# A change to a kernel

A Trainium2 kernel in Tile for eight cores. Each change is traced through the code before it is run; then its result is given, and at the end why.

## The inputs

From the reference program:

~~~python
kernel_name = 'mk_macaron_d1_jaxref_r8_3406a5'
~~~

The reference program's inputs, by name, type and shape, before any split over the cores:

~~~text
L0_attn_x: bfloat16 [4, 512, 128]
L0_attn_Wq: bfloat16 [128, 1024]
L0_attn_Wk: bfloat16 [128, 1024]
L0_attn_Wv: bfloat16 [128, 1024]
L0_attn_Wo: bfloat16 [1024, 128]
L0_ffn_router_w: bfloat16 [128, 8]
L0_ffn_w1: bfloat16 [8, 128, 128]
L0_ffn_w2: bfloat16 [8, 128, 128]
L0_ffn_shared_gate_up: bfloat16 [128, 256]
L0_ffn_shared_down: bfloat16 [128, 128]
L0_ffn_shared_gate_w: bfloat16 [128, 1]
~~~

## The kernel

This version passes the check below.

~~~python
import concourse.bass as bass
import concourse.tile as tile
from concourse import mybir
from concourse.masks import make_identity
F32 = mybir.dt.float32
BF = mybir.dt.bfloat16
H = mybir.dt.float16
ALU = mybir.AluOpType
ACT = mybir.ActivationFunctionType
AX = mybir.AxisListType
BIG = 1.0e30
def input_shard_spec():
    return {"L0_attn_x": (("core_a", "core_b"), None, None)}
def kernel(tc, ins, outs):
    nc = tc.nc
    out = outs[0]
    x_d = ins["L0_attn_x"]
    with (
        tc.tile_pool(name="const", bufs=1) as cp,
        tc.tile_pool(name="work", bufs=2) as wp,
        tc.tile_pool(name="psum", bufs=1, space=bass.MemoryType.PSUM) as pp,
    ):
        pid = nc.partition_id()
        half = pid & 1
        x_sb = cp.tile([128, 4, 128], BF, name="x_sb")
        nc.sync.dma_start(out=x_sb[:], in_=x_d[0].rearrange("(p t) d -> p t d", p=128))
        rw = cp.tile([128, 9], BF, name="rw")
        nc.scalar.dma_start(out=rw[:, 0:8], in_=ins["L0_ffn_router_w"][:, :])
        nc.scalar.dma_start(out=rw[:, 8:9], in_=ins["L0_ffn_shared_gate_w"][:, :])
        w1 = cp.tile([128, 8, 128], BF, name="w1")
        nc.sync.dma_start(out=w1[:], in_=ins["L0_ffn_w1"].rearrange("e d f -> d e f"))
        sgu = cp.tile([128, 256], BF, name="sgu")
        nc.sync.dma_start(out=sgu[:], in_=ins["L0_ffn_shared_gate_up"][:, :])
        w2 = cp.tile([128, 8, 128], BF, name="w2")
        nc.sync.dma_start(out=w2[:], in_=ins["L0_ffn_w2"].rearrange("e f d -> f e d"))
        sd = cp.tile([128, 128], BF, name="sd")
        nc.sync.dma_start(out=sd[:], in_=ins["L0_ffn_shared_down"][:, :])
        wq = cp.tile([128, 1024], BF, name="wq")
        nc.sync.dma_start(out=wq[:], in_=ins["L0_attn_Wq"][:, :])
        wk = cp.tile([128, 1024], BF, name="wk")
        nc.sync.dma_start(out=wk[:], in_=ins["L0_attn_Wk"][:, :])
        wv = cp.tile([128, 1024], BF, name="wv")
        nc.sync.dma_start(out=wv[:], in_=ins["L0_attn_Wv"][:, :])
        wo = cp.tile([128, 8, 128], BF, name="wo")
        nc.sync.dma_start(out=wo[:], in_=ins["L0_attn_Wo"].rearrange("(p r) n -> r p n", r=128))
        nc.scalar.preload_act_table_set("natural_log_exp_and_others")
        ident = cp.tile([128, 128], H, name="ident")
        make_identity(nc, ident[:])
        ind8 = cp.tile([128, 8], H, name="ind8")
        ind8f = cp.tile([128, 8], F32, name="ind8f")
        nc.vector.tensor_reduce(out=ind8f[:], in_=ident[:].rearrange("p (j i) -> p j i", i=16), axis=AX.X, op=ALU.add)
        nc.vector.tensor_copy(ind8[:], ind8f[:])
        indP = cp.tile([128, 8, 16], H, name="indP")
        nc.gpsimd.memset(indP[:], 0.0)
        for r0 in (0, 64):
            nc.gpsimd.tensor_copy(indP[r0:r0 + 8], ident[r0:r0 + 8, r0:r0 + 8].unsqueeze(2).to_broadcast([8, 8, 16]))
        NG = 32
        rst = cp.tile([128, NG], F32, name="rst")
        nc.vector.memset(rst[:], 0.0)
        nc.vector.memset(rst[:].rearrange("p (a j) -> p a j", j=8)[:, :, 0:1], -BIG)
        gns, dds = [], []
        for k in range(3):
            gn = cp.tile([128, 2, 2, 64], H, name=f"gn{k}")
            nc.gpsimd.memset(gn[:], 0.0)
            gns.append(gn)
            dd = cp.tile([128, 2, 4, 8], F32, name=f"dd{k}")
            nc.gpsimd.memset(dd[:, 0], -BIG)
            nc.gpsimd.memset(dd[:, 1], 0.0)
            dds.append(dd)
        msk = cp.tile([128, NG], F32, name="msk")
        nc.gpsimd.memset(msk[:], 1.0)
        nc.gpsimd.memset(msk[:].rearrange("p (a j) -> p a j", j=8)[:, :, 7:8], 0.0)
        last = {}
        def after(a, b):
            tc.add_manual_dep(a.ins, b.ins.name, mybir.DependencyInfo(mybir.DependencyClass.NoSync, mybir.DependencyReason.DATA), reason="order")
        def load_set(name):
            i = nc.scalar.preload_act_table_set(name)
            if "act" in last:
                after(i, last["act"])
            last["set"] = i
        def act(*a, **k):
            i = nc.scalar.activation(*a, **k)
            if "set" in last:
                after(i, last["set"])
            last["act"] = i
            return i
        def layernorm(xin, T, nm):
            st = wp.tile([128, T, 6], F32, name=f"st_{nm}")
            mv = wp.tile([128, T, 2], F32, name=f"mv_{nm}")
            for t in range(T):
                nc.vector.bn_stats(out=st[:, t, :], in_=xin[:, t, :])
            for t in range(T):
                nc.vector.bn_aggr(out=mv[:, t, :], in_=st[:, t, :])
            rs = wp.tile([128, T], F32, name=f"rs_{nm}")
            ve = wp.tile([128, T], F32, name=f"ve_{nm}")
            nc.vector.tensor_scalar(out=ve[:], in0=mv[:, :, 1], scalar1=1e-5, scalar2=None, op0=ALU.add)
            act(rs[:], ve[:], ACT.Ln)
            act(rs[:], rs[:], ACT.Exp, scale=-0.5)
            if nm != "b":
                load_set("silu_and_others")
            xn = wp.tile([128, T, 128], H, name=f"xn_{nm}")
            for t in range(T):
                nc.vector.tensor_scalar(out=xn[:, t, :], in0=xin[:, t, :], scalar1=mv[:, t, 0:1], scalar2=rs[:, t:t + 1], op0=ALU.subtract, op1=ALU.mult)
            ps = pp.tile([128, T * 128], H, name=f"tp_{nm}", tag="m")
            for t in range(T):
                nc.tensor.transpose(ps[:, t * 128:(t + 1) * 128], xn[:, t, :], ident[:])
            xnT = wp.tile([128, T * 128], H, name=f"xnT_{nm}")
            nc.vector.tensor_copy(xnT[:], ps[:])
            return xnT
        def ffn(xnT, T, nm):
            n = T * 128
            lgp = pp.tile([128, T, 9], F32, name=f"lg_{nm}", tag="m")
            for t in range(T):
                nc.tensor.matmul(lgp[:, t, :], lhsT=xnT[:, t * 128:(t + 1) * 128], rhs=rw[:], start=True, stop=True)
            L = wp.tile([128, T, 9], F32, name=f"L_{nm}")
            nc.vector.tensor_copy(L[:], lgp[:])
            m8 = wp.tile([128, T, 8], F32, name=f"m8_{nm}")
            for t in range(T):
                nc.vector.max(out=m8[:, t, :], in_=L[:, t, 0:8])
            ex = wp.tile([128, T, 8], F32, name=f"ex_{nm}")
            nc.vector.tensor_tensor(out=ex[:], in0=L[:, :, 0:8], in1=m8[:, :, 0:1].to_broadcast([128, T, 8]), op=ALU.subtract)
            th = wp.tile([128, T, 9], F32, name=f"th_{nm}")
            act(th[:, :, 0:8], ex[:], ACT.Tanh, scale=0.5)
            act(th[:, :, 8:9], L[:, :, 8:9], ACT.Tanh, scale=0.5)
            dn = wp.tile([128, T, 8], F32, name=f"dn_{nm}")
            nc.vector.tensor_scalar(out=dn[:], in0=th[:, :, 0:8], scalar1=-1.0, scalar2=1.0, op0=ALU.mult, op1=ALU.add)
            nc.vector.reciprocal(dn[:], dn[:])
            nc.vector.scalar_tensor_tensor(out=ex[:], in0=th[:, :, 0:8], scalar=1.0, in1=dn[:], op0=ALU.add, op1=ALU.mult)
            den = wp.tile([128, T, 1], F32, name=f"den_{nm}")
            nc.vector.tensor_reduce(out=den[:], in_=ex[:], axis=AX.X, op=ALU.add)
            nc.vector.tensor_scalar(out=den[:], in0=den[:], scalar1=2.0, scalar2=None, op0=ALU.mult)
            rec = wp.tile([128, T, 1], F32, name=f"rec_{nm}")
            nc.vector.reciprocal(rec[:], den[:])
            mk = wp.tile([128, T, 8], F32, name=f"mk_{nm}")
            nc.vector.tensor_tensor(out=mk[:], in0=L[:, :, 0:8], in1=m8[:, :, 1:2].to_broadcast([128, T, 8]), op=ALU.is_ge)
            nc.vector.tensor_tensor(out=mk[:], in0=mk[:], in1=rec[:, :, 0:1].to_broadcast([128, T, 8]), op=ALU.mult)
            cw = wp.tile([128, T, 9], H, name=f"cw_{nm}")
            nc.vector.tensor_tensor(out=cw[:, :, 0:8], in0=ex[:], in1=mk[:], op=ALU.mult)
            nc.vector.tensor_scalar(out=cw[:, :, 8:9], in0=th[:, :, 8:9], scalar1=0.25, scalar2=0.25, op0=ALU.mult, op1=ALU.add)
            ec = 1024 // n
            y = pp.tile([128, T, 128], F32, name=f"y_{nm}", tag="o")
            def cbt(es):
                cb = pp.tile([128, len(es), n], H, name=f"cb_{nm}", tag="S", bufs=2)
                for i, e in enumerate(es):
                    for t in range(T):
                        nc.tensor.transpose(cb[:, i, t * 128:(t + 1) * 128], cw[:, t, e:e + 1].to_broadcast([128, 128]), ident[:])
                return cb
            def down(hc, es):
                for i, e in enumerate(es):
                    for t in range(T):
                        nc.tensor.matmul(y[:, t, :], lhsT=hc[:, i, t * 128:(t + 1) * 128], rhs=(w2[:, e, :] if e < 8 else sd[:]), start=(e == 0 and t == 0), stop=(e == 8), skip_group_check=True)
            for e0 in range(0, 8, ec):
                es = list(range(e0, e0 + ec))
                h = pp.tile([128, ec, n], F32, name=f"h_{nm}", tag="ST", bufs=2)
                for i, e in enumerate(es):
                    nc.tensor.matmul(h[:, i, :], lhsT=w1[:, e, :], rhs=xnT[:], start=True, stop=True)
                s = wp.tile([128, ec, n], H, name=f"s_{nm}", bufs=3)
                act(s[:], h[:], ACT.Silu)
                cb = cbt(es)
                hc = wp.tile([128, ec, n], H, name=f"hc_{nm}", bufs=3)
                nc.vector.tensor_tensor(out=hc[:], in0=s[:], in1=cb[:], op=ALU.mult)
                down(hc, es)
            gu = pp.tile([128, 2, n], F32, name=f"gu_{nm}", tag="ST", bufs=2)
            for i in range(2):
                nc.tensor.matmul(gu[:, i, :], lhsT=sgu[:, i * 128:(i + 1) * 128], rhs=xnT[:], start=True, stop=True)
            sg = wp.tile([128, n], H, name=f"sg_{nm}")
            act(sg[:], gu[:, 0, :], ACT.Silu)
            if nm == "a":
                load_set("natural_log_exp_and_others")
            su = wp.tile([128, n], H, name=f"su_{nm}")
            nc.vector.tensor_tensor(out=su[:], in0=sg[:], in1=gu[:, 1, :], op=ALU.mult)
            cb = cbt([8])
            hc = wp.tile([128, 1, n], H, name=f"hcs_{nm}")
            nc.vector.tensor_tensor(out=hc[:], in0=su[:].unsqueeze(1), in1=cb[:], op=ALU.mult)
            down(hc, [8])
            return y
        warm = cp.tile([128, 512], H, name="warm")
        nc.vector.memset(warm[:].bitcast(F32), 0.0)
        wps = pp.tile([128, 512], F32, name="wps", tag="o")
        for _ in range(10):
            nc.tensor.matmul(wps[:], lhsT=warm[:, 0:128], rhs=warm[:], start=True, stop=True)
        xnT = layernorm(x_sb, 4, "a")
        y1 = ffn(xnT, 4, "a")
        x1 = cp.tile([128, 4, 128], F32, name="x1")
        nc.vector.tensor_tensor(out=x1[:], in0=y1[:], in1=x_sb[:], op=ALU.add)
        x2T = layernorm(x1, 4, "b")
        QT = cp.tile([128, 8, 256], H, name="QT")
        KT = cp.tile([128, 8, 512], H, name="KT")
        V = cp.tile([128, 4, 16, 64], H, name="V")
        xq = wp.tile([128, 256], H, name="xq")
        nc.vector.tensor_copy(xq[:], x2T[:, bass.ds(half * 256, 256)])
        x1o = wp.tile([128, 2, 128], F32, name="x1o")
        nc.vector.tensor_copy(x1o[:], x1[:, bass.ds(half * 2, 2), :])
        def projq(p0, n):
            q = pp.tile([128, n, 256], F32, name="pq", tag="ST", bufs=2)
            for i in range(n):
                nc.tensor.matmul(q[:, i, :], lhsT=wq[:, (p0 + i) * 128:(p0 + i + 1) * 128], rhs=xq[:], start=True, stop=True)
            nc.scalar.activation(QT[:, p0:p0 + n, :], q[:], ACT.Copy, scale=0.125)
        def projk(p0, n, eng):
            k = pp.tile([128, n, 512], F32, name="pk", tag="ST", bufs=2)
            for i in range(n):
                nc.tensor.matmul(k[:, i, :], lhsT=wk[:, (p0 + i) * 128:(p0 + i + 1) * 128], rhs=x2T[:], start=True, stop=True)
            eng(KT[:, p0:p0 + n, :], k[:])
        def projv(kt):
            v = pp.tile([128, 2, 512], F32, name="pv", tag="ST", bufs=2)
            for i in range(2):
                nc.tensor.matmul(v[:, i, :], lhsT=x2T[:, kt * 128:(kt + 1) * 128], rhs=wv[:, i * 512:(i + 1) * 512], start=True, stop=True)
            nc.scalar.copy(V[:, kt, :, :].rearrange("p h d -> p (h d)"), v[:].rearrange("p a b -> p (a b)"))
        oT = cp.tile([128, 8, 256], H, name="oT")
        St, bmt, gTt, PTt, rpt, alt, czt, Wt, stt, opt = ({} for _ in range(10))
        def S(p, k):
            qt, par = divmod(k, 2)
            rows = slice(par * 64, par * 64 + 64)
            St[p, k] = pp.tile([128, 512], F32, name="S", tag="S", bufs=2)
            nc.tensor.matmul(St[p, k][:], lhsT=QT[rows, p, qt * 128:(qt + 1) * 128], rhs=KT[rows, p, :], start=True, stop=True)
        def red(p, k):
            if k == 0:
                bmt[p] = wp.tile([128, 4, 8], F32, name="bm", bufs=2)
            nc.vector.tensor_reduce(out=bmt[p][:, k, :], in_=St[p, k][:].rearrange("p (t j i) -> p j t i", j=8, i=16), axis=AX.XY, op=ALU.max)
        def maxes(p):
            m = wp.tile([128, NG], F32, name="m", bufs=2)
            bmt[p, "m"] = m
            nc.vector.tensor_tensor_scan(out=m[:], data0=rst[:], data1=bmt[p][:].rearrange("p a j -> p (a j)"), initial=-BIG, op0=ALU.add, op1=ALU.max)
        def gneg(p):
            g = gns[p % 3][:].rearrange("p a b s -> p (a b) s")[:, :, 0:8]
            m3 = bmt[p, "m"][:].rearrange("p (a j) -> p a j", j=8)
            nc.vector.tensor_scalar(out=g, in0=m3, scalar1=-1.0, scalar2=None, op0=ALU.mult)
            dd = dds[p % 3]
            nc.gpsimd.tensor_tensor(out=dd[:, 0, :, 1:8], in0=g[:, :, 1:8], in1=g[:, :, 0:7], op=ALU.subtract)
            nc.gpsimd.tensor_tensor(out=dd[:, 1, :, 0:7], in0=m3[:, :, 0:7], in1=g[:, :, 1:8], op=ALU.add)
        def gtr(p):
            gp = pp.tile([128, 2, 128], H, name="gp", tag="o")
            for qt in range(2):
                nc.tensor.transpose(gp[:, qt, :], gns[p % 3][:, qt].rearrange("p b s -> p (b s)"), ident[:])
            opt["g"] = gp
        def gev(p):
            gTt[p] = wp.tile([128, 256], H, name="gT", bufs=2)
            nc.scalar.copy(gTt[p][:], opt["g"][:].rearrange("p a b -> p (a b)"))
        def alpha(p):
            alt[p] = wp.tile([128, NG], F32, name="al", bufs=2)
            act(alt[p][:], dds[p % 3][:, 0].rearrange("p a j -> p (a j)"), ACT.Exp)
        def qk(p, kk):
            if kk == 0:
                PTt[p] = wp.tile([128, 2, 4, 256], H, name="PT", bufs=5)
            st = pp.tile([128, 2, 2, 256], F32, name="st", tag="ST", bufs=2)
            stt[p, kk] = st
            for k1 in range(2):
                kt = 2 * kk + k1
                for par in range(2):
                    rows = slice(par * 64, par * 64 + 64)
                    nc.tensor.matmul(st[:, par, k1, :], lhsT=KT[rows, p, kt * 128:(kt + 1) * 128], rhs=QT[rows, p, :], start=(k1 == 0), stop=False, skip_group_check=True)
        def bias(p, kk):
            for k1 in range(2):
                for par in range(2):
                    rows = slice(par * 64, par * 64 + 64)
                    nc.tensor.matmul(stt[p, kk][:, par, k1, :], lhsT=indP[rows].rearrange("p j i -> p (j i)"), rhs=gTt[p][rows, :], start=False, stop=True, skip_group_check=True)
        def pexp(p, kk):
            act(PTt[p][:, :, 2 * kk:2 * kk + 2, :], stt[p, kk][:], ACT.Exp)
        def rsum(p, kk):
            if kk == 0:
                rpt[p] = pp.tile([128, 4, 8], F32, name="rp", tag="o")
            for c in range(4):
                qt, par = divmod(c, 2)
                for kt in (2 * kk, 2 * kk + 1):
                    nc.tensor.matmul(rpt[p][:, c, :], lhsT=PTt[p][:, par, kt, qt * 128:(qt + 1) * 128], rhs=ind8[:], start=(kt == 0 and c == 0), stop=(kt == 3), skip_group_check=True)
        def lscan(p):
            l = wp.tile([128, NG], F32, name="l", bufs=2)
            nc.vector.tensor_tensor_scan(out=l[:], data0=alt[p][:], data1=rpt[p][:].rearrange("p a j -> p (a j)"), initial=0.0, op0=ALU.mult, op1=ALU.add)
            czt[p] = l
        def lnl(p):
            ln = wp.tile([128, NG], F32, name="ln", bufs=2)
            l = czt[p]
            act(ln[:], l[:], ACT.Ln)
            czt[p] = ln
        def wscan(p):
            e = wp.tile([128, NG], F32, name="e", bufs=2)
            nc.vector.tensor_tensor(out=e[:], in0=dds[p % 3][:, 1].rearrange("p a j -> p (a j)"), in1=czt[p][:], op=ALU.subtract)
            lw = wp.tile([128, NG], F32, name="lw", bufs=2)
            nc.vector.tensor_tensor_scan(out=lw[:, ::-1], data0=msk[:, ::-1], data1=e[:, ::-1], initial=0.0, op0=ALU.mult, op1=ALU.add)
            czt[p] = lw
        def wexp(p):
            lw = czt[p]
            w = wp.tile([128, NG], H, name="w", bufs=2)
            act(w[:], lw[:], ACT.Exp)
            czt[p] = w
        def wbc(p, eng=nc.gpsimd):
            w = czt[p]
            w16 = wp.tile([128, 4, 128], H, name="w16", bufs=2)
            eng.tensor_copy(w16[:].rearrange("p a (j i) -> p (a j) i", i=16), w[:].unsqueeze(2).to_broadcast([128, NG, 16]))
            czt[p] = w16
        def wtr(p):
            Wt[p] = pp.tile([128, 2, 256], H, name="W", tag="m")
            for c in range(4):
                qt, par = divmod(c, 2)
                nc.tensor.transpose(Wt[p][:, par, qt * 128:(qt + 1) * 128], czt[p][:, c, :], ident[:])
        def wmul(p, par):
            PT = PTt[p]
            nc.vector.tensor_tensor(out=PT[:, par], in0=PT[:, par], in1=Wt[p][:, par, :].unsqueeze(1).to_broadcast([128, 4, 256]), op=ALU.mult)
        def pv(p, tag="o", bufs=1):
            o = pp.tile([128, 256], F32, name="op", tag=tag, bufs=bufs)
            opt[p] = o
            for kt in range(4):
                for par in range(2):
                    nc.tensor.matmul(o[par * 64:par * 64 + 64, :], lhsT=V[:, kt, 2 * p + par, :], rhs=PTt[p][:, par, kt, :], start=(kt == 0), stop=(kt == 3))
        def oev(p):
            nc.scalar.copy(oT[:, p, :], opt[p][:])
        def wo_acc(ap, p):
            for qt in range(2):
                nc.tensor.matmul(ap[:, qt, :], lhsT=oT[:, p, qt * 128:(qt + 1) * 128], rhs=wo[:, p, :], start=(p == 0 and qt == 0), stop=(p == 7), skip_group_check=True)
        NP = 8
        sc = nc.scalar.copy
        extra = {
            0: [lambda: projk(1, 1, sc), lambda: projq(2, 2), lambda: projk(2, 2, sc), lambda: projv(0)],
            1: [lambda: projv(1)],
            2: [lambda: projk(4, 2, sc), lambda: projq(4, 2)],
            3: [lambda: projv(2), lambda: projv(3)],
            4: [lambda: projk(6, 2, sc), lambda: projq(6, 2)],
        }
        order = tc.manual_schedule()
        order.__enter__()
        projk(0, 1, nc.vector.tensor_copy)
        projq(0, 2)
        S(0, 0)
        S(0, 1)
        for t in range(NP):
            ex = extra.get(t, [])
            if t >= 4:
                pv(t - 3)
            red(t, 0)
            if t >= 2:
                wscan(t - 2)
                wexp(t - 2)
                wbc(t - 2)
            S(t, 2)
            red(t, 1)
            if t >= 4:
                oev(t - 3)
            S(t, 3)
            for f in ex[:2] if t == 0 else ex[:1]:
                f()
            if t == 4:
                pv(0, "ST", 2)
                oev(0)
            red(t, 2)
            if t >= 1:
                rsum(t - 1, 0)
                rsum(t - 1, 1)
            if t + 1 < NP:
                S(t + 1, 0)
            if t >= 2:
                wtr(t - 2)
            red(t, 3)
            for f in ex[2:] if t == 0 else ex[1:]:
                f()
            if t + 1 < NP:
                S(t + 1, 1)
            maxes(t)
            if t >= 1:
                lscan(t - 1)
                lnl(t - 1)
            gneg(t)
            gtr(t)
            gev(t)
            alpha(t)
            qk(t, 0)
            bias(t, 0)
            qk(t, 1)
            bias(t, 1)
            if t == 7:
                wscan(6)
                wexp(6)
                wbc(6)
            pexp(t, 0)
            pexp(t, 1)
            if t >= 2:
                wmul(t - 2, 0)
                wmul(t - 2, 1)
        pv(5, "S", 2)
        wtr(6)
        rsum(7, 0)
        rsum(7, 1)
        oev(5)
        wmul(6, 0)
        wmul(6, 1)
        lscan(7)
        lnl(7)
        pv(6, "S", 2)
        wscan(7)
        wexp(7)
        wbc(7, nc.vector)
        oev(6)
        wtr(7)
        wmul(7, 0)
        wmul(7, 1)
        ap = pp.tile([128, 2, 128], F32, name="ap", tag="ST", bufs=2)
        for p in range(7):
            wo_acc(ap, p)
        pv(7)
        oev(7)
        wo_acc(ap, 7)
        order.__exit__(None, None, None)
        x2 = cp.tile([128, 2, 128], F32, name="x2")
        nc.vector.tensor_tensor(out=x2[:], in0=ap[:], in1=x1o[:], op=ALU.add)
        x3T = layernorm(x2, 2, "c")
        y3 = ffn(x3T, 2, "c")
        mine = cp.tile([128, 2, 128], BF, name="mine")
        nc.vector.tensor_tensor(out=mine[:], in0=y3[:], in1=x2[:], op=ALU.add)
        every = cp.tile([128, 8, 256], BF, name="every")
        with tc.collective(replica_groups=[list(range(8))], shared_outs=[every[:]], sems=1) as cc:
            (recv,) = cc.sems
            inc = cc.remote_dma_broadcast_einops(every[:], mine[:].rearrange("p t d -> p (t d)"), remote_sem=recv, repeat="R p f -> S p R f")
            cc.wait_inc(recv, 16, acquire=[every[:]])
        nc.sync.dma_start(
            out=out.rearrange("b (p h t) d -> p b h (t d)", p=128, h=2),
            in_=every[:].rearrange("p (b h) f -> p b h f", h=2),
        )
~~~

## The check

Each version is built for the chip and then run in the instruction-level simulator with its race detector on. The run must end, and the outputs must be finite and agree with the reference within bounds. A version can fail by a data race, a semaphore race, a deadlock, NaN or inf, wrong values, a read of memory that it has not written, or a refusal by the build. The simulator fills memory that was never written with NaN and refuses most reads of bytes that still belong to an earlier tile. Tile gives a tile its slot at its first write; tiles of one tag take their slots in the order in which the code first writes them, while other ready work may be reordered; a deadlock over slots is found when the kernel is built.

## Change 1, to the kernel above

~~~diff
--- before.py
+++ after.py
@@ -229,7 +229,7 @@
             nc.gpsimd.tensor_tensor(out=dd[:, 0, :, 1:8], in0=g[:, :, 1:8], in1=g[:, :, 0:7], op=ALU.subtract)
             nc.gpsimd.tensor_tensor(out=dd[:, 1, :, 0:7], in0=m3[:, :, 0:7], in1=g[:, :, 1:8], op=ALU.add)
         def gtr(p):
-            gp = pp.tile([128, 2, 128], H, name="gp", tag="o")
+            gp = pp.tile([128, 2, 128], H, name="gp", tag="ST", bufs=2)
             for qt in range(2):
                 nc.tensor.transpose(gp[:, qt, :], gns[p % 3][:, qt].rearrange("p b s -> p (b s)"), ident[:])
             opt["g"] = gp
@@ -272,9 +272,12 @@
             l = czt[p]
             act(ln[:], l[:], ACT.Ln)
             czt[p] = ln
-        def wscan(p):
+        def esub(p):
             e = wp.tile([128, NG], F32, name="e", bufs=2)
             nc.vector.tensor_tensor(out=e[:], in0=dds[p % 3][:, 1].rearrange("p a j -> p (a j)"), in1=czt[p][:], op=ALU.subtract)
+            czt[p] = e
+        def wscan(p):
+            e = czt[p]
             lw = wp.tile([128, NG], F32, name="lw", bufs=2)
             nc.vector.tensor_tensor_scan(out=lw[:, ::-1], data0=msk[:, ::-1], data1=e[:, ::-1], initial=0.0, op0=ALU.mult, op1=ALU.add)
             czt[p] = lw
@@ -322,72 +325,78 @@
         projq(0, 2)
         S(0, 0)
         S(0, 1)
+        S01 = lambda p: (S(p, 0), S(p, 1))
+        red(0, 0)
+        S(0, 2)
+        red(0, 1)
+        S(0, 3)
         for t in range(NP):
             ex = extra.get(t, [])
-            if t >= 4:
-                pv(t - 3)
-            red(t, 0)
-            if t >= 2:
-                wscan(t - 2)
-                wexp(t - 2)
-                wbc(t - 2)
-            S(t, 2)
-            red(t, 1)
-            if t >= 4:
-                oev(t - 3)
-            S(t, 3)
-            for f in ex[:2] if t == 0 else ex[:1]:
-                f()
-            if t == 4:
-                pv(0, "ST", 2)
-                oev(0)
+            if t == 0:
+                ex[0]()
+                ex[1]()
+                ex = ex[2:]
             red(t, 2)
-            if t >= 1:
-                rsum(t - 1, 0)
-                rsum(t - 1, 1)
-            if t + 1 < NP:
-                S(t + 1, 0)
-            if t >= 2:
-                wtr(t - 2)
             red(t, 3)
-            for f in ex[2:] if t == 0 else ex[1:]:
-                f()
-            if t + 1 < NP:
-                S(t + 1, 1)
             maxes(t)
-            if t >= 1:
-                lscan(t - 1)
-                lnl(t - 1)
             gneg(t)
             gtr(t)
             gev(t)
             alpha(t)
+            if t >= 2:
+                wmul(t - 2, 0)
+            if t >= 1:
+                lscan(t - 1)
+                lnl(t - 1)
+            if t >= 2:
+                wmul(t - 2, 1)
+            if t + 1 < NP:
+                S01(t + 1)
             qk(t, 0)
             bias(t, 0)
             qk(t, 1)
             bias(t, 1)
-            if t == 7:
-                wscan(6)
-                wexp(6)
-                wbc(6)
+            if t >= 1:
+                esub(t - 1)
+            if t + 1 < NP:
+                red(t + 1, 0)
+                S(t + 1, 2)
+            if t >= 1:
+                wscan(t - 1)
             pexp(t, 0)
+            if t >= 1:
+                wexp(t - 1)
+                wbc(t - 1)
+            if t >= 3:
+                pv(t - 2)
             pexp(t, 1)
-            if t >= 2:
-                wmul(t - 2, 0)
-                wmul(t - 2, 1)
-        pv(5, "S", 2)
+            if t >= 3:
+                oev(t - 2)
+            if t + 1 < NP:
+                red(t + 1, 1)
+                S(t + 1, 3)
+            if t < NP - 1:
+                if t >= 1:
+                    wtr(t - 1)
+                rsum(t, 0)
+                rsum(t, 1)
+            for f in ex:
+                f()
+            if t == 3:
+                pv(0, "ST", 2)
+                oev(0)
         wtr(6)
         rsum(7, 0)
         rsum(7, 1)
-        oev(5)
-        wmul(6, 0)
-        wmul(6, 1)
         lscan(7)
         lnl(7)
-        pv(6, "S", 2)
+        wmul(6, 0)
+        esub(7)
         wscan(7)
         wexp(7)
-        wbc(7, nc.vector)
+        wbc(7)
+        wmul(6, 1)
+        pv(6, "S", 2)
         oev(6)
         wtr(7)
         wmul(7, 0)
~~~

### Trace

1. The diff in order.
 - `gtr`: `gp` moves from tag "o" (1 slot) to tag "ST" (2 slots of two banks).
 - `wscan` is split: new `esub(p)` writes tile `e` and stores it in `czt[p]`; `wscan` reads `czt[p]`.
 - Before the loop: `S01` is defined, and `red(0, 0)`, `S(0, 2)`, `red(0, 1)`, `S(0, 3)` are hoisted.
 - Loop: S and `red` of pair t+1 run inside iteration t. `wmul` moves near the top, `rsum(t)` and `wtr(t-1)` to the end. The `w` chain lags by one trip, not two. `pv(t - 2)` runs from t=3, `for f in ex` goes near the end, and `pv(0, "ST", 2)` moves from t=4 to t=3.
 - Tail: `pv(5, "S", 2)` and `oev(5)` go, `esub(7)` is added, `wbc(7)` uses the default engine, and `wmul(6, ·)` is spread out.

2. PSUM space. Tag m holds 1 bank, o 1, S 2×1 and ST 2×2, which makes 8. `gp` is 2·128·2 = 512 bytes per partition, below the ST slot of 4096. The sum stays at the 8 banks of 2 KiB that the Trainium skill's page on PSUM gives.

3. Can the ST slots lock? Trip 0 takes projk(1), projq(2), gp0, st00, st01, projk(2), projv(0). `gev(0)` is written before `qk(0, 0)`, so st01 can take gp0's slot or any other freed one. Both `pexp` precede the next ST tile. In trip 3 the order is gp3, st30, st31, both `pexp(3)`, then projv(2), projv(3) and `pv(0, "ST", 2)`, each evacuated by its own copy. In trip 7 it is gp7, st70, st71, and `ap` comes after the `pexp` calls. Every third tile follows the last reader of the first.

4. Tag "o", one slot. Trip 0 writes rp0 in `rsum(0, ·)`. Trip 1 reads it in `lscan(0)`, then writes rp1. Trip 3: `lscan(2)` reads rp2, `pv(1)` takes the slot, `oev(1)` reads it, and `rsum(3, 0)` takes it next. Trip 7: `lscan(6)`, `pv(5)`, `oev(5)`, and after the loop `rsum(7, 0)`. `lscan(7)` precedes the final `pv(7)`. No cycle arises.

5. Tag "m", one slot. W0 is written in trip 1 by `wtr(0)` and read in trip 2 by `wmul(0, 0)` and `wmul(0, 1)`, before `wtr(1)` at the end of that trip. In trip 7, `wmul(5, ·)` precedes the tail's `wtr(6)`, and both `wmul(6, ·)` precede `wtr(7)`. This holds.

6. Tag "S", two slots. S00 and S01 are written; `red(0, 0)` frees one for S02, `red(0, 1)` one for S03. Trip 0 reads both with `red(0, 2)` and `red(0, 3)`, then `S01(1)` writes two. `red(1, 0)` comes before `S(1, 2)`, and `red(1, 1)` before `S(1, 3)`. `pv(6, "S", 2)` comes after `red(7, 3)`. Closed.

7. Does `czt[p]` change names in the right order? For p=0: `lscan(0)` gives l, `lnl(0)` gives ln, `esub(0)` gives e, `wscan(0)` gives lw, then w and w16, all in trip 1, ending with `wtr(0)`. For p=7 the tail keeps this order. `esub` is the old VectorE subtraction on the same SBUF operands. `wbc(7)` on GpSimd reads and writes SBUF only, so no PSUM rule is touched.

8. Ring tiles. `dds[p % 3]` of p is read by `esub(p)` in trip p+1, and rewritten in trip p+3. `al` has two slots: alpha(t) is written while alpha(t-1) waits for `lscan(t - 1)` in the same trip. PT has five slots: PT5 begins in trip 5, and PT0's last reader is `pv(0)` in trip 3. Nothing collides.

9. Are QT and KT written before the earlier S calls? `S01(1)` in trip 0 needs KT pair 1, from `ex[0]()`, and QT pair 1, from `projq(0, 2)`. `S01(2)` in trip 1 needs `projk(2, 2)`, run at the end of trip 0, and `projq(2, 2)`, run by `ex[1]()`. `S01(4)` in trip 3 needs `projk(4, 2)` and `projq(4, 2)`, from the end of trip 2. `S01(6)` in trip 5 uses trip 4's. All are in time.

10. Is V written before the earlier `pv`? Its writers are `projv(0)` in extra[0], `projv(1)` in extra[1], and `projv(2), projv(3)` in extra[3]. The `extra` dictionary lies outside all hunks, so it is unaltered. The list now runs in `for f in ex: f()`, after `rsum(t, ·)`.
 In trip 3, `if t >= 3: pv(t - 2)` calls `pv(1)` between `pexp(3, 0)` and `pexp(3, 1)`. That is earlier in the code than trip 3's `for f in ex`.

11. What does `pv(1)` read? It loops kt = 0..3 with `lhsT=V[:, kt, 2 * p + par, :]`, so V[:, 2, 2:4, :] and V[:, 3, 2:4, :] are read. No instruction has written kt=2 or kt=3 by then; V is not memset, and the only writer is the copy `V[:, kt, :, :]` in `projv`. Could scheduling put the writer first? Dependencies follow the traced order: the read has no earlier writer for those bytes, and the later copy becomes a write after that read. The region runs inside `tc.manual_schedule()`. The read therefore comes first.
 In the version before, `pv(1)` was called at t=4, after trip 3's list, so the lag change removed that distance. `pv(0)` in trip 3 is placed after the list and is safe; only `pv(1)` is early.

12. Remaining places. `pv(2)` to `pv(5)` in trips 4 to 7 find all four V blocks, and their `wmul(t - 2, ·)` calls sit earlier in the same trip. `oev` covers pairs 0 to 7 before `wo_acc` uses them: 0 and 1 in trip 3, 2 to 5 in trips 4 to 7, 6 and 7 in the tail.

13. Weighing. Slots, rings and names hold, so a build refusal or deadlock is not indicated. The certain fault is the TensorE read of V blocks 2 and 3 by `pv(1)` in trip 3, from SBUF bytes never written. Those bytes hold the NaN fill, which would also spread into `oT[:, 1, :]` and the output, but the unwritten read is met first. The forecast is a failure by that read.

Verdict before the run: it reads memory that it has not written, or goes out of bounds (chance of passing: 3 in 100).

### Result

The version read memory that it had not written, or went out of bounds.

~~~text
concourse.bass_interp.WorkerFailure: Worker process crashed during simulation: 1 (exit code 1), 2 (exit code 1), 3 (exit code 1), 4 (exit code 1), 5 (exit code 1), 6 (exit code 1), 7 (exit code 1), 8 (exit code 1)
Worker 1 raised RuntimeError: Attempt to read data for sbuf tensor V_386 (id: 64) accessed memory that's uninitialized
(The other workers' errors are in this exception's `raised`, and on stderr.)
~~~

## Trying a fix

Steps 10 and 11 found it. The message's V_386 is the tile `V`: in trip 3 `pv(1)` reads its blocks 2 and 3, which `projv(2)` and `projv(3)` write only afterwards. A repair must place both writers before that read; ending trip 2 with them keeps the new lag.

~~~diff
--- before.py
+++ after.py
@@ -316,6 +316,5 @@
             0: [lambda: projk(1, 1, sc), lambda: projq(2, 2), lambda: projk(2, 2, sc), lambda: projv(0)],
             1: [lambda: projv(1)],
-            2: [lambda: projk(4, 2, sc), lambda: projq(4, 2)],
-            3: [lambda: projv(2), lambda: projv(3)],
+            2: [lambda: projk(4, 2, sc), lambda: projq(4, 2), lambda: projv(2), lambda: projv(3)],
             4: [lambda: projk(6, 2, sc), lambda: projq(6, 2)],
         }
~~~

All four blocks of V are then written before trip 3 starts, so `pv(1)` and `pv(0)` both read finished data. Trip 2 allocates four ST tiles after both `pexp` calls, each evacuated by its own ScalarE copy before the next, so two slots suffice and the eight banks are unchanged. Projections of pairs 4 and 5 still precede `S01(4)`. The remaining risk is a second fault hidden by the early stop; the orders of tags o, m and S show none. Chance of passing: 92 in 100.

The patched version passed the check.

The pass confirms that V's four blocks are written before `pv(1)` reads them, and that tag "ST" still closes with four projection tiles at the end of trip 2. The patched version was not run on a chip. It cures the fault by moving the two writers ahead of the read, with no dependency added by hand. It gives up the placement of the last two V projections in trip 3, and keeps every hunk of the change.

## Why change 1 failed

The check refuses most reads of bytes never written, this one among them, and Tile makes a reader wait only for writers that the code issued before it. In the kernel before the change, `pv(1)` was called at t=4, after the whole list of trip 3, so the read waited for both writers. On a chip, by the code's order, `pv(1)` would multiply by whatever those bytes held (not run).

The trace in hindsight. Step 11 decided it, from step 10's list of V writers, and both hold. The message confirms V as the tensor, though not the kt. Step 1 is loose where it says that `red` of pair t+1 runs inside iteration t, since only `red(t + 1, 0)` and `red(t + 1, 1)` do, as step 6 has it. Step 11's remark on `tc.manual_schedule()` rests on a name whose definition is not printed, but the traced order already suffices. The patched version moves only `projv(2)` and `projv(3)`, so its pass bears on the trip 3 order of tag "o" in step 4, which it runs unchanged. Step 3's order of "ST" tiles in trip 3 is not what it runs, as the two V tiles now come in trip 2.

To carry over. When a software-pipelined loop shortens a stage's lag, list for each moved read every producer block it covers, including those issued from a side table such as `extra`. Check in every trip that makes such a read that all of them come earlier in code order.
